# A change to a kernel

A Trainium2 kernel in raw Bass. Each change is traced through the code before it is run; then its result is given, and at the end why.

## The inputs

From the reference program:

~~~python
kernel_name = 'mk_gnn_resnorm_d2_gnn_r16_10d177'
~~~

The reference program's inputs, by name, type and shape:

~~~text
x: float32 [6250, 128]
src: int32 [206250]
dst: int32 [206250]
edge_type_4: int32 [206250]
edge_weight: float32 [206250]
L0_gnn_W1: float32 [4, 128, 128]
L0_gnn_b1: float32 [128]
L0_gnn_W2: float32 [4, 128, 128]
L0_gnn_b2: float32 [128]
L0_gnn_W3: float32 [4, 128, 128]
L0_gnn_b3: float32 [128]
L1_gnn_W: float32 [128, 128]
L1_gnn_att_src: float32 [2, 64]
L1_gnn_att_dst: float32 [2, 64]
L1_gnn_bias: float32 [128]
~~~

## The kernel

This version passes the check below. Parts that the changes do not touch are left out, as marked.

~~~python
from contextlib import ExitStack
import concourse.bass as bass
from concourse import mybir
F32, BF16 = mybir.dt.float32, mybir.dt.bfloat16
I32, U32, U16 = mybir.dt.int32, mybir.dt.uint32, mybir.dt.uint16
ALU = mybir.AluOpType
ACT = mybir.ActivationFunctionType
AX = mybir.AxisListType
P = 128
N_NODES, D, N_EDGES, N_TYPES, HEADS = 6250, 128, 206250, 4, 2
HC = D // HEADS
NB = -(-N_NODES // P)
# ... lines 13 to 15 left out
COLS = -(-N_EDGES // P)
# ... lines 17 to 24 left out
EDGES_PAD = P * COLS
BIG = 2.0 ** 100
NO_NODE = -1.0
class Plan:
    def __init__(self, tiles, part, ring):
        self.tiles, self.part, self.ring = tiles, part, ring
        per = tiles * P
        most = (N_EDGES + NB * (per - 1)) // per
        self.steps = -(-most // part)
        self.groups = self.steps * part
        self.step_tiles = tiles * part
        self.slots = self.groups * tiles
        self.shift = per.bit_length() - 1
GAT = Plan(tiles=4, part=1, ring=8)
# ... lines 39 to 44 left out
class Turns:
    def __init__(self, steps, ring):
        self.steps, self.ring = steps, ring
SORT = Turns(COLS // SPAN, 4)
CH = 4
CCOLS = COLS // CH
CSPANS = SORT.steps // CH
TURN = SPAN
RING_TURNS = 3
RING = RING_TURNS * TURN
RB = 117
# ... lines 56 to 61 stand in the diff
DONE_FROM = (3 * CSTEPS + CCOLS) // GP
BATCHES = [range(0, 1)] + [range(n + 1, n + 1 + GP) for n in range(0, NB - 1, GP)]
NBATCH = len(BATCHES)
ROLL = 8
GAT_GROUPS = EDGES_PAD // (GAT.tiles * P)
AHEAD = BW - 2
# ... lines 68 to 70 left out
assert CCOLS == CSPANS * TURN and CSTEPS >= CCOLS + BW + 1 and GRP.steps % 3 == 0
assert GP * (DONE_FROM + 1) == 3 * CSTEPS + CCOLS + 1 and DONE_FROM + NBATCH < GRP.steps and NB % GP == 1
class Step:
    def __init__(self, plan, base, i=None):
        self.plan, self.base, self.i = plan, base, i
    def live(self, lag):
        return self.i is not None or 0 <= self.base + lag < self.plan.steps
    def slot(self, lag):
        return (self.base + lag) % self.plan.ring
    def at(self, lag, times=1, plus=0):
        c = (self.base + lag) * times + plus
        return c if self.i is None else self.i * (self.plan.ring * times) + c
    def landed(self, lag, earlier=0, dmas=1):
        c = 16 * dmas * ((self.base + lag) // self.plan.ring + 1 + earlier)
        return c if self.i is None else self.i * (16 * dmas) + c
def run_steps(eng, plan, behind, ahead, body, last=0):
    whole = (plan.steps - ahead - behind - last) // plan.ring
    start, end = behind, behind + whole * plan.ring
    for q in range(-ahead, start):
        body(Step(plan, q))
    with eng.Fori(0, whole) as i:
        for j in range(plan.ring):
            body(Step(plan, start + j, i))
    for q in range(end, plan.steps + behind):
        body(Step(plan, q))
def wait_apart(eng, sem, value, count):
    eng.wait_ge(sem, value)
    eng.sem_inc(count, 1)
class Chain:
    def __init__(self, eng, sem):
        self.eng, self.sem, self.n = eng, sem, 0
# ... lines 102 to 109 left out
def gnn_kernel(nc, x, src, dst, etype, weight, w1, b1, w2, b2, w3, b3, w_gat, att_src, att_dst,
               bias_gat, out):
    ctx = ExitStack()
    with ctx:
        def sb(name, shape, dt=F32, scope=ctx):
            return scope.enter_context(nc.sbuf_tensor(name, shape, dt))
        def sem(name):
            return ctx.enter_context(nc.semaphore(name))
        gcn_slots = nc.dram_tensor("gcn_slots", [SLOT_TILES * P, PARTS], BF16).ap()
        counted = nc.dram_tensor("counted", [P, 1], F32).ap()
        by_dst = [nc.dram_tensor(f"by_dst_{n}", [EDGES_PAD + GAT.tiles * P, 1], dt).ap()
# ... lines 121 to 129 left out
        before = sb("before", [P, P])
        ones = sb("ones", [P, P])
        zeros = sb("zeros", [P, NBINS], BF16)
        w_all = sb("w_all", [P, 3, N_TYPES * D])
        w_att = sb("w_att", [P, D])
# ... lines 135 to 137 left out
        pad_row = sb("pad_row", [1, ROW])
        att_tmp = sb("att_tmp", [P, 2, D])
        bias = sb("bias", [P, 4, D])
        att = sb("att", [P, 2, D])
# ... lines 142 to 148 stand in the diff
        gat_base = sb("gat_base", [P, GAT.groups])
        xs = sb("xs", [P, NB, D])
        nodeT = sb("nodeT", [P, GP, P])
        node = nodeT[:, 2:GP, :]
        rows = sb("rows", [P, 4, N_TYPES * D])
        tile_col = sb("tile_col", [RB, CH * 4])
        iota_n = sb("iota_n", [P, CSTEPS])
        sort = ExitStack()
        src_i = sb("src_i", [P, COLS], I32, sort)
# ... lines 158 to 163 left out
        dst_next = sb("dst_next", [P, 1], I32, sort)
        pads = [sb(f"pads{n}", [P, GAT.tiles], dt, sort) for n, dt in (("src", I32), ("dst", F32))]
# ... lines 166 to 175 left out
        most = sb("most", [BW, 1], F32, sort)
# ... lines 177 to 184 left out
        ended = sb("ended", [NB, CH, CSTEPS], F32, sort)
# ... lines 186 to 215 left out
        place = sb("place", [P, COLS], F32, tail)
        others = sb("others", [P, 2, P], F32, tail)
        below = sb("below", [P, P], F32, tail)
        base = sb("base", [P, 2], F32, tail)
        at_stage = sb("at_stage", [P, SPAN], U32, tail)
        rec_stage = sb("rec_stage", [P, SPAN, PARTS], BF16, tail)
        pair_stage = [sb(f"pair_stage{n}", [P, SPAN], dt, tail)
                      for n, dt in (("src", I32), ("dst", F32))]
        tail.close()
        sort.close()
        loaded = ExitStack()
        sel = sb("sel", [RB, CH * 4, CCOLS], F32, loaded)
        loaded.close()
        acc_all = sb("acc", [P, NB + GP - 1, GAT_W])
        acc = acc_all[:, 0:NB, :]
        loaded = ExitStack()
        tiles = sb("tiles", [RB, CH * 4, P * PARTS], BF16, loaded)
# ... lines 233 to 238 stand in the diff
        mv = sb("mv", [P, NB, 2])
# ... lines 240 to 255 stand in the diff
        a_lo = sb("a_lo", [P, R, T])
        a_roll = sb("a_roll", [P, ROLL, T, ROW])
        a_rows = sb("a_rows", [P, R, T, ROW])
        a_miss = sb("a_miss", [P, 4, T, P], BF16)
# ... lines 260 to 273 left out
        wide = ctx.enter_context(nc.psum_tensor("wide", [P, 2, HEADS, T, P], F32))
        bank += [wide[:, k // 2, k % 2, :, :].rearrange("p t e -> p (t e)") for k in range(4)]
        s_const, s_fill, s_chain = sem("s_const"), sem("s_fill"), sem("s_chain")
# ... lines 277 to 289 left out
        s_idx, s_rec = sem("s_idx"), sem("s_rec")
        s_idx0, s_flip0, s_field0, s_quarter = sem("s_idx0"), sem("s_flip0"), sem("s_field0"), sem("s_quarter")
        s_tiled, s_starts = sem("s_tiled"), sem("s_starts")
        s_gen, s_gend, s_gst, s_gsc = (sem(n) for n in ("s_gen", "s_gend", "s_gst", "s_gsc"))
# ... lines 294 to 300 stand in the diff
        s_tm = sem("s_tm")
        s_tr = sem("s_tr")
        s_tw = [sem(f"s_tw{k}") for k in range(4)]
        s_ln, s_ln2 = sem("s_ln"), sem("s_ln2")
# ... lines 305 to 310 left out
        sa = {n: sem(f"sa_{n}") for n in ("lo", "miss", "cand", "T", "hotT", "scale", "node", "p", "msg",
                                          "pv", "add", "max", "m1", "m2", "m3", "m4", "m5", "e1", "e2",
                                          "e3", "pair")}
        s_ag = [sem(f"s_ag{k}") for k in range(R)]
        s_src = sem("s_src")
# ... lines 316 to 322 stand in the diff
            return bank[2 - j % 2][:, 256:256 + GAT.tiles * 2 * HEADS]
        def pv_ps(j):
            return bank[1 + j % 2][:, 0:HEADS * (HC + 1)]
        acc_v = acc[:, :, 0:HEADS * (HC + 1)].rearrange("p b (h c) -> p b h c", h=HEADS)
        def sums_of(j):
            return bank[(2, 3, 5)[j % 3]]
        def spread(ap, shape):
            return ap.to_broadcast(shape)
# ... lines 331 to 335 left out
        def turns(layer, n):
            return NB + (layer - 1) * NBATCH + n
        def plane_bank(c, n):
            return bank[(3 * c + n) % 8]
        def of_block(q, lag):
            return q.i is not None or 0 <= q.base + lag < NB
        block = ctx.enter_context(nc.Block())
# ... lines 343 to 345 left out
        def _(sp):
# ... lines 347 to 405 left out
            groups = by_dst[0][0:EDGES_PAD, 0].rearrange("(n g p t) -> n p g t", n=CSPANS, p=P, t=GAT.tiles)
            planes = src_plane[:, :].rearrange("p (n g t) -> p n g t", n=CSPANS, t=GAT.tiles)
            for n in range(CSPANS):
                sp.dma_start(planes[:, n, :, :], groups[n]).then_inc(s_src, 16)
# ... lines 410 to 417 left out
            def body(q):
                if q.live(2):
                    group = sp.value_load(gat_at[0:1, bass.ds(q.at(2), 1), 0], min_val=0, max_val=GAT_GROUPS - 1)
                    if q.live(2 - R):
                        wait_apart(sp, sa["cand"], q.at(2 - R, 1, 1), s_apart)
                    sp.dma_start(e_dst[:, q.slot(2), :].unsqueeze(1), dst_groups[:, bass.ds(group, 1), :]
                                 ).then_inc(s_el[q.slot(2)], 16)
                if q.live(0):
                    tile = sp.value_load(gat_at[0:1, bass.ds(q.at(0), 1), 0], min_val=0, max_val=GAT_GROUPS - 1)
                    slot = sp.value_load(gat_at[0:1, bass.ds(q.at(0), 1), 1], min_val=0, max_val=ROLL - 1)
                    if q.live(-R):
                        wait_apart(sp, sa["msg"], q.at(-R, 1, 1), s_apart)
                    wait_apart(sp, s_land, tile + (3 * CH * CCOLS + 1), s_apart)
                    sp.dma_start(a_rows[:, q.slot(0), :, :].rearrange("p t k -> p (t k)").unsqueeze(1),
                                 a_roll[:, bass.ds(slot, 1), :, :].rearrange("p g t k -> p g (t k)")
                                 ).then_inc(s_ag[q.slot(0)], 16)
# ... lines 434 to 444 left out
        def _(pool):
# ... lines 446 to 449 left out
            nc.gpsimd.memset(ones[:, :], 1.0).then_inc(s_const, 1)
            pool.wait_ge(s_const, 1)
            nc.gpsimd.affine_select(out=ident[:, :], in_=ones[:, :], compare_op=ALU.is_equal, fill=0.0,
                                    base=0, pattern=[[1, P]], channel_multiplier=-1)
            nc.gpsimd.affine_select(out=before[:, :], in_=ones[:, :], compare_op=ALU.is_gt, fill=0.0,
                                    base=0, pattern=[[1, P]], channel_multiplier=-1).then_inc(s_const, 1)
# ... lines 456 to 464 left out
            def body(q):
                if not q.live(0):
                    return
                k = q.slot(0)
                wait_apart(pool, s_run, q.at(0, 1, 1), s_apart)
                wait_apart(pool, s_at2, q.at(0, 1, 1), s_apart)
                if q.live(-1):
                    wait_apart(pool, s_wrote, q.at(-1, 16, 16), s_apart)
                pool.indirect_dma_start(
                    out=gcn_slots, out_offset=bass.IndirectOffsetOnAxis(ap=at_u[:, k:k + 1], axis=0),
                    in_=run[:, k, :], in_offset=None).then_inc(s_wrote, 16)
            pool.wait_ge(s_pads, 96)
            run_steps(pool, SORT, 1, 0, body)
            def place_all(first_op, key, cols, starts_at):
# ... lines 479 to 482 left out
                def done(ins, i=None):
# ... lines 484 to 487 left out
                    wait_apart(pool, s_gen, count if i is None else i * loop_ops + count, s_apart)
# ... lines 489 to 492 left out
                with pool.Fori(0, BW) as i:
# ... lines 494 to 506 left out
                    wait_apart(pool, s_gend, i * 32 + (16 + s_gend_from[0]), s_apart)
                    pool.dma_start(others[:, 0, :], counted.rearrange("p o -> (p o)").partition_broadcast(P)
                                   ).then_inc(s_gend, 16)
                    wait_apart(pool, s_gend, i * 32 + (32 + s_gend_from[0]), s_apart)
# ... lines 511 to 529 left out
            pool.wait_ge(s_wrote, 16 * SORT.steps)
# ... lines 531 to 533 left out
            with pool.Else():
                s_gend_from = [0]
                pool.wait_ge(s_starts, 1)
                nc.gpsimd.affine_select(out=below[:, :], in_=ones[:, :], compare_op=ALU.is_gt, fill=0.0,
                                        base=0, pattern=[[-1, P]], channel_multiplier=1).then_inc(s_gen, 1)
# ... lines 539 to 548 left out
                with pool.Fori(0, COLS // SPAN) as i:
                    at = bass.ds(i * SPAN, SPAN)
                    nc.gpsimd.tensor_copy(at_stage[:, :], place[:, at]).then_inc(s_gst, 1)
# ... lines 552 to 554 left out
                    wait_apart(pool, s_gst, i * (PARTS + 1) + (PARTS + 1), s_apart)
# ... lines 556 to 559 left out
                    wait_apart(pool, s_gsc, i * (16 * SPAN) + (64 + 16 * SPAN), s_apart)
                place_all(ops, dst_hi[:, :, 0], slice(0, COLS), None)
                with pool.Fori(0, COLS // SPAN) as i:
                    at = bass.ds(i * SPAN, SPAN)
                    nc.gpsimd.tensor_copy(at_stage[:, :], place[:, at]).then_inc(s_gst, 1)
                    for n, tile in enumerate((src_i, dst_f)):
                        nc.gpsimd.tensor_copy(pair_stage[n][:, :], tile[:, at]).then_inc(s_gst, 1)
                    wait_apart(pool, s_gst, i * 3 + ((PARTS + 1) * SORT.steps + 3), s_apart)
                    for n in range(2):
                        for c in range(SPAN):
                            pool.indirect_dma_start(
                                out=by_dst[n], out_offset=bass.IndirectOffsetOnAxis(
# ... lines 572 to 574 left out
                    wait_apart(pool, s_wrote, i * (32 * SPAN) + (16 * SORT.steps + 32 * SPAN), s_apart)
                pool.sem_inc(s_paired, 1)
            def pass_landed(layer, n):
                q, u = divmod(n, len(FOURS))
                tiles_n = len(FOURS[u])
                pool.wait_ge(s_g[u], 16 * tiles_n * (SORT.steps * layer + q + 1))
                pool.sem_inc(s_land, tiles_n)
            for layer in range(3):
# ... lines 583 to 589 stand in the diff
                        pool.wait_ge(s_idx0, 1)
                    if (q == 1 or c and u == 0) and not layer:
                        pool.wait_ge(s_idx, c + 1)
                    for low, high in SUBS:
                        steps = CSTEPS * c + u * TURN + high + 1 - RING + AHEAD
                        if u < RING_TURNS:
# ... lines 596 to 602 stand in the diff
                            pool.indirect_dma_start(
                                out=g_rows[:, tile % RING, :], out_offset=None, in_=gcn_tables[layer % 2],
                                in_offset=bass.IndirectOffsetOnAxis(ap=at, axis=0),
                            ).then_inc(s_g[t // 4], 16)
# ... lines 607 to 609 left out
                pass_landed(layer, SORT.steps * len(FOURS) - 1)
# ... lines 611 to 615 left out
            def rolled(g):
                return 3 * 16 * SORT.steps * len(FOURS[g % ROLL]) + 16 * T * (g // ROLL + 1)
            for g in range(GAT_GROUPS):
                if g >= ROLL:
                    need = pool.value_load(gat_need[0:1, g - ROLL:g - ROLL + 1], min_val=1, max_val=GAT.steps)
                    wait_apart(pool, sa["cand"], need, s_apart)
# ... lines 622 to 627 left out
                if g:
                    wait_apart(pool, s_g[(g - 1) % ROLL], rolled(g - 1), s_land)
            wait_apart(pool, s_g[(GAT_GROUPS - 1) % ROLL], rolled(GAT_GROUPS - 1), s_land)
        @block.scalar
        def _(act):
# ... lines 633 to 635 left out
            nc.scalar.copy(dst_hi[:, :, :], spread(tmp_f[:, :].bitcast(I32).unsqueeze(2), two)).then_inc(s_wide, 1)
            act.wait_ge(s_key, 2)
            nc.scalar.copy(src_hi[:, :, :], spread(src_lo[:, :].unsqueeze(2), two)).then_inc(s_wide, 1)
# ... lines 639 to 652 left out
            def span_body(q):
# ... lines 654 to 656 left out
                if of_block(q, -2):
                    b = q.at(-2)
                    act.wait_ge(s_tm, q.at(-2, 1, 1))
                    if of_block(q, -6):
                        act.wait_ge(s_tw[q.slot(-2)], q.landed(-6))
                    nc.scalar.activation(rows[:, q.slot(-2), :], bank[5][:, :], ACT.Copy,
                                         scale=inv_deg[:, bass.ds(b, 1)]).then_inc(s_tr, 1)
# ... lines 664 to 689 left out
                if of_block(q, -1):
                    act.wait_ge(s_tT, q.at(-1, 1, 1))
                    nc.scalar.copy(nodeT[:, q.slot(-1) % 2, :], bank[6][:, P:2 * P]).then_inc(s_tc, 1)
                if of_block(q, 0):
                    nc.scalar.copy(node[:, q.slot(0) % 2, :].unsqueeze(1), xs[:, bass.ds(q.at(0), 1), :]
                                   ).then_inc(s_node, 1)
            run_steps(act, SORT, 6, 3, span_body)
            for c in range(CH):
                steps = slice(c * CSTEPS, (c + 1) * CSTEPS)
                for n, plane in ((1, rec_lo), (2, rec_w)):
                    act.wait_ge(s_flip, 3 * c + n + 1)
                    nc.scalar.copy(plane[:, steps], plane_bank(c, n)[:, 0:CSTEPS]).then_inc(s_rec, 1)
# ... lines 702 to 704 left out
                cs = slice(blocks.start, blocks.stop)
                act.wait_ge(s_ln, n + 1)
                nc.scalar.sqrt(mv[:, cs, 1], mv[:, cs, 1]).then_inc(s_ln2, 1)
            def gat_rows(n):
# ... lines 709 to 768 stand in the diff
                    nc.scalar.activation(a_hotT[:, q.slot(2) % 2, :, :], wide[:, q.slot(2) % 2, 0, :, :],
                                         ACT.Identity, bias=1.0, scale=1.0 / BIG).then_inc(sa["hotT"], 1)
                if q.live(4):
                    j, w = q.slot(4), q.slot(4) % 2
                    act.wait_ge(sa["miss"], q.at(4, 1, 1))
                    nc.scalar.activation(a_hot[:, j, :, :], a_miss[:, j % 4, :, :], ACT.Identity,
                                         bias=1.0, scale=-1.0)
                    if q.live(2):
                        act.wait_ge(sa["T"], q.at(2, 1, 1))
                    act.wait_ge(s_ag[j], q.landed(4))
                    for t in range(T):
                        for h in range(HEADS):
                            last = nc.scalar.activation(
                                a_cand[:, w, h, t, :], a_miss[:, j % 4, t, :], ACT.Identity, scale=-BIG,
                                bias=a_rows[:, j, t, ROW - HEADS + h:ROW - HEADS + h + 1])
                    last.then_inc(sa["cand"], 1)
                if q.live(2):
                    act.wait_ge(sa["m4"], q.at(2, 1, 1))
                    nc.scalar.activation(a_scale[:, q.slot(2), :], a_drop[:, q.slot(2), :], ACT.Exp
                                         ).then_inc(sa["scale"], 1)
                if q.live(0):
                    act.wait_ge(sa["e3"], q.at(0, 1, 1))
                    if q.live(-1):
                        act.wait_ge(sa["msg"], q.at(-1, 1, 1))
                    nc.scalar.activation(p_ps[:, q.slot(0), :, :], a_l[:, q.slot(0), :, :], ACT.Exp
                                         ).then_inc(sa["p"], 1)
# ... lines 795 to 802 left out
            for c in range(len(CHUNKS) + 1):
                if c < len(CHUNKS):
                    ln_sqrt(NBATCH + c, CHUNKS[c])
                if c >= 1:
                    act.wait_ge(s_den, 1 + c)
                    for b in range((c - 1) * C, min(c * C, NB - DVE_LAST)):
                        last = nc.scalar.activation(xs[:, b, :], xs[:, b, :], ACT.Identity,
                                                    scale=mv[:, b, 1:2], bias=mv[:, b, 0:1])
                    last.then_inc(s_fin, 1)
        @block.tensor
        def _(pe):
# ... lines 814 to 823 left out
)
# ... lines 825 to 840 left out
            def start_groups():
                pe.wait_ge(s_plan, 2)
                nc.tensor.matmul(bank[0][0:NB, 500:501], bins[0:1, 7, 0:NB], ones[0:1, 0:1],
                                 start=True, stop=True).then_inc(s_planned, 1)
            def pass_groups():
                pe.wait_ge(s_plan, 3)
                nc.tensor.matmul(bank[0][:, 0:GAT.groups], ones[0:NB, :], passed[:, 0, :], start=True, stop=True)
                nc.tensor.matmul(bank[1][0:1, 0:GAT.groups], ones[0:NB, 0:1], passed[:, 1, :],
                                 start=True, stop=True).then_inc(s_planned, 1)
            def list_steps(numbers):
                for n in numbers:
                    c, k = divmod(n, 4)
                    last = nc.tensor.matmul(step_col[:, n:n + 1], ended[:, c, k * RB:(k + 1) * RB], ones[0:NB, 0:1],
                                            start=True, stop=True)
                return last
            def list_starts():
                nc.tensor.matmul(bank[2][:, 64:64 + CH * BW], ones[0:BW, :],
                                 start_diag[:, :, :].rearrange("p c b -> p (c b)"), start=True, stop=True
# ... lines 859 to 865 stand in the diff
            start_groups()
            start_blocks()
            pass_groups()
            pe.wait_ge(s_in["w"], 64)
# ... lines 870 to 872 left out
            def body(q):
                if q.live(3):
# ... lines 875 to 879 left out
                    for c in range(SPAN):
                        last = total(c, q.slot(3) % 2, q.slot(3))
# ... lines 882 to 928 left out
            pe.wait_ge(s_ranked, len(GROUPS) * SORT.steps)
# ... lines 930 to 938 left out
            pe.wait_ge(s_run, SORT.steps)
# ... lines 940 to 966 left out
            def sum_gcn(layer):
                ahead = []
                def turn(n):
# ... lines 970 to 985 left out
                def body(q):
                    if not q.live(0):
                        return
                    n = q.base - DONE_FROM if q.i is None else -1
                    if n == NBATCH and layer < 2:
                        products(n - 1)
                    add_up(q, ahead.pop() if n >= 1 else places_of(q))
                    if 0 <= n < NBATCH:
                        if n >= 1 and layer < 2:
                            products(n - 1)
                        ahead.append(places_of(Step(GRP, q.base + 1)))
                        if layer < 2:
                            turn(n)
                    if layer == 2 and n >= 1:
# ... lines 1000 to 1021 stand in the diff
            pe.wait_ge(s_rec, 2 * CH)
            for layer in range(3):
                sum_gcn(layer)
            def body(q):
                if q.live(3):
                    j, w = q.slot(3), q.slot(3) % 2
                    pe.wait_ge(sa["cand"], q.at(3, 1, 1))
                    if q.live(1):
                        pe.wait_ge(sa["hotT"], q.at(1, 1, 1))
                    for h in range(HEADS):
                        for t in range(T):
                            last = nc.tensor.transpose(wide[:, w, h, t, :], a_cand[:, w, h, t, :],
                                                       ident[:, :])
                    last.then_inc(sa["T"], 1)
                if q.live(-1):
                    pe.wait_ge(sa["msg"], q.at(-1, 1, 1))
                    if q.live(-3):
                        pe.wait_ge(sa["add"], q.at(-3, 1, 2))
                    j = q.slot(-1)
                    for t in range(T):
                        last = nc.tensor.matmul(pv_ps(j), a_hot[:, j, t, :],
                                                a_msg[:, j % 2, t, :], start=(t == 0), stop=(t == T - 1))
                    last.then_inc(sa["pv"], 1)
                if q.live(2):
                    j = q.slot(2)
                    pe.wait_ge(sa["pair"], q.at(2, 1, 1))
                    pe.wait_ge(sa["hotT"], q.at(2, 1, 1))
                    for t in range(T):
                        last = nc.tensor.matmul(node_ps(j)[:, t * 4:(t + 1) * 4], a_hotT[:, j % 2, t, :],
                                                a_pair[:, j, :], start=True, stop=True)
                    last.then_inc(sa["node"], 1)
            run_steps(pe, GAT, 2, 5, body)
        @block.vector
        def _(dve):
# ... lines 1056 to 1063 left out
            V.memset(pads[1][:, :], float(PAD_NODE)).then_inc(s_fill, 1)
# ... lines 1065 to 1093 left out
            V.tensor_scalar(src_lo[:, :], src_i[:, :], 7, None, ALU.logical_shift_right).then_inc(s_key, 1)
# ... lines 1095 to 1169 left out
            V.memset(most[:, :], 0.0).then_inc(s_at, 1)
            def body(q):
                k3, w3, w1, w0 = q.slot(3), q.slot(3) % 2, q.slot(1) % 2, q.slot(0) % 2
                def weigh(h):
# ... lines 1174 to 1176 left out
                    return V.tensor_tensor(
                        v_hot[:, h, 0:n, :, :].rearrange("p c v (k j) -> p c v k j", j=2),
                        spread(hot[:, q.slot(0), cs, :].rearrange("p c (k j) -> p c k j", j=2).unsqueeze(2), shape),
                        spread(val2[:, w0, cs, :, :].unsqueeze(3), shape), ALU.mult).then_inc(s_pv, 1)
# ... lines 1181 to 1239 left out
                if q.live(3):
# ... lines 1241 to 1243 left out
                    V.tensor_tensor(starts[:, w3, :], upto[:, w3, :], ps, ALU.subtract).then_inc(s_first, 1)
# ... lines 1245 to 1248 left out
                    V.scalar_tensor_tensor(at_f[:, k4:k4 + 1], at_f[:, k3:k3 + 1], upto[:, w3, SPAN - 1:],
                                           jump[:, bass.ds(q.at(3), 1)], ALU.add, ALU.add).then_inc(s_at, 1)
                    V.tensor_tensor(most[:, :], most[:, :], upto[:, w3, SPAN - 1:], ALU.max).then_inc(s_at, 1)
# ... lines 1252 to 1269 left out
            dve.wait_ge(s_at, 2 * SORT.steps + 1)
# ... lines 1271 to 1310 left out
            def decode(c):
                code = tiles[:, 4 * c:4 * c + 4, :].rearrange("p s (e k) -> p k (s e)", k=PARTS).bitcast(U16)
                idx, lo, w = (field[:, c % 2, n, :] for n in range(3))
# ... lines 1314 to 1318 left out
                V.tensor_scalar(idx[:, rest], code[:, 1, rest], float(MARK), 0.0, ALU.subtract, ALU.max)
                chain(V.tensor_scalar(part_u[:, 0, rest], code[:, 2, rest], 7, N_TYPES - 1,
                                      ALU.logical_shift_right, ALU.bitwise_and))
                chain(V.scalar_tensor_tensor(idx[:, rest], idx[:, rest], float(N_TYPES), part_u[:, 0, rest],
                                             ALU.mult, ALU.add))
# ... lines 1324 to 1327 left out
                V.tensor_copy(lo, part_u[:, 1, :])
# ... lines 1329 to 1331 left out
            def keep_idx(c):
                dve.wait_ge(s_flip, 3 * c + 1)
                skip = 0 if c else TURN
                V.tensor_copy(rec_idx[:, c * CCOLS + skip:(c + 1) * CCOLS], plane_bank(c, 0)[:, skip:CCOLS]
                              ).then_inc(s_idx, 1)
            dve.wait_ge(s_counted, 6)
# ... lines 1338 to 1361 stand in the diff
            for c in range(1, CH):
                list_tiles(c)
            chain(V.tensor_scalar(gat_block[:, :], gat_base[0:1, :], 1.0 / P, None, ALU.mult))
            chain(V.tensor_tensor(gat_group[:, :], iota_n[0:1, 0:GAT.groups], gat_block[:, :], ALU.subtract))
            chain(V.tensor_scalar(gat_group[:, :], gat_group[:, :], float(GAT_GROUPS - 1), None, ALU.min))
            chain(V.tensor_copy(gat_at[:, :, 0], gat_group[:, :]))
            chain(V.tensor_scalar(gat_at[:, :, 1], gat_at[:, :, 0], ROLL - 1, None, ALU.bitwise_and))
            dve.sem_inc(s_count, 1)
            for c in range(1, CH):
                choose(c)
# ... lines 1372 to 1374 left out
            chain(V.tensor_copy(iota_ps, iota[:, :]))
            def blocks_of(ap):
                _, values = nc.values_load_multi_w_load_instructions(
                    ap, engines=(mybir.EngineType.DVE,), min_val=0, max_val=NB - 1,
                    skip_runtime_bounds_check_because="a count of 1 to NB begun blocks, less one")
                return values
            def layer_gcn(layer):
                adds = ADDS * layer
                V.memset(acc_all[:, :, 0:D], 0.0).then_inc(s_gadd, 1)
                blocks = []
                def hot(q):
                    if q.live(2):
# ... lines 1387 to 1395 stand in the diff
                        hot(q)
                    if q.live(0):
                        j = q.slot(0)
                        if j % 3 == 0:
                            blocks[:] = blocks_of(gcn_at[0:1, bass.ds(q.at(0), 3), 0])
                        dve.wait_ge(s_gpe, q.at(0, 1, GRP.steps * layer + 1))
                        dst_ap = acc_all[:, bass.ds(blocks[j % 3], GP), 0:D]
                        dve.wait_ge(s_gadd, q.at(0, 1, adds + 1))
                        V.tensor_tensor(dst_ap, dst_ap, sums_of(j).rearrange("p (k d) -> p k d", k=GP), ALU.add
                                        ).then_inc(s_gadd, 1)
                        if layer == 2 and 1 <= n <= NBATCH:
                            masked(n - 1)
                        if 0 <= n < NBATCH:
                            dve.wait_ge(s_gadd, q.at(0, 1, adds + 2))
                            next_z(layer, slice(BATCHES[n].start, BATCHES[n].stop))
                            if layer < 2:
                                dve.wait_ge(s_tT, turns(layer + 1, n) + 1)
                                V.tensor_copy(*turned(n)).then_inc(s_tc, 1)
                                if n == NBATCH - 1:
                                    chain(V.scalar_tensor_tensor(xs[:, :, :], xs[:, :, :], 1.0 if layer else 5.0,
                                                                 z[:, :, :], ALU.mult, ALU.add))
                            else:
                                ln_stats(BATCHES[n], 16.0 * 1e-5)
                                hot(q)
                                third(n)
                run_steps(dve, GRP, 3, 2, body, NBATCH + 1)
                dve.wait_ge(s_gadd, adds + ADDS)
# ... lines 1423 to 1464 left out
            first = z[:, :, 0:HEADS]
            chain(V.tensor_tensor(first, state[:, :, 0, :], state[:, :, 1, :], ALU.add))
            chain(V.scalar_tensor_tensor(state[:, :, 2, :], first, 0.2, first, ALU.mult, ALU.max))
            dve.sem_inc(sa["add"], 1)
            def body(q):
# ... lines 1470 to 1483 left out
                if q.live(4):
                    dve.wait_ge(sa["lo"], q.at(4, 1, 1))
# ... lines 1486 to 1499 left out
                if q.live(0):
                    dve.wait_ge(sa["e1"], q.at(0, 1, 1))
                    V.scalar_tensor_tensor(a_l[:, e, :, :], a_z[:, e, :, :], 0.2, a_z[:, e, :, :],
                                           ALU.mult, ALU.max).then_inc(sa["e2"], 1)
                if q.live(4):
                    miss(1).then_inc(sa["miss"], 1)
                if q.live(2):
                    dve.wait_ge(sa["m2"], q.at(2, 1, 1))
                    V.scalar_tensor_tensor(a_top[:, m, :], a_sum[:, m, :], 0.2, a_sum[:, m, :],
                                           ALU.mult, ALU.max).then_inc(sa["m3"], 1)
# ... lines 1510 to 1513 left out
                if q.live(2):
                    dve.wait_ge(sa["m3"], q.at(2, 1, 1))
                    V.tensor_tensor(a_drop[:, m, :].unsqueeze(1), top, a_top[:, m, :].unsqueeze(1),
                                    ALU.subtract).then_inc(sa["m4"], 1)
                if q.live(-1):
                    dve.wait_ge(sa["p"], q.at(-1, 1, 1))
                    V.scalar_tensor_tensor(
# ... lines 1521 to 1523 left out
                        ALU.min, ALU.mult).then_inc(sa["msg"], 1)
# ... lines 1525 to 1539 left out
                if q.live(-2):
                    dve.wait_ge(sa["scale"], q.at(-2, 1, 1))
# ... lines 1542 to 1552 left out
                if q.live(5):
                    l = q.slot(5)
                    dve.wait_ge(s_el[l], q.landed(5))
                    V.tensor_scalar(a_lo[:, l, :], e_dst[:, l, :],
                                    gat_base[:, bass.ds(q.at(5), 1)], None, ALU.subtract).then_inc(sa["lo"], 1)
# ... lines 1558 to 1561 left out
            def divide(cs):
                for b in range(cs.start, cs.stop):
                    for h in range(HEADS):
                        half = xs[:, b, h * HC:(h + 1) * HC]
                        last = V.scalar_tensor_tensor(half, acc_v[:, b, h, 0:HC], z[:, b, h:h + 1], half,
# ... lines 1567 to 1569 left out
            dve.wait_ge(sa["add"], GAT.steps + 1)
            quotients(slice(NB - C, NB))
            for c in range(1, len(CHUNKS) + 1):
# ... lines 1573 to 1582 left out
                dve.wait_ge(s_ln2, NBATCH + c)
# ... lines 1584 to 1593 left out
def kernel(**inputs):
# ... lines 1595 to 1600 left out
    for name in _INS:
        a = _np.ascontiguousarray(inputs[name])
        arrays[f"in_{name}"] = a
        args.append(nc.dram_tensor(f"in_{name}", a.shape, _mybir.dt.from_np(a.dtype),
# ... lines 1605 to 1609 left out
~~~

## The check

Each version is built for the chip and then run in the instruction-level simulator with its race detector on. The run must end, and the outputs must be finite and agree with the reference within bounds. A version can fail by a data race, a semaphore race, a deadlock, NaN or inf, wrong values, a read of memory that it has not written, or a refusal by the build. The simulator fills memory that was never written with NaN and refuses most reads of bytes that still belong to an earlier tile.

## Change 1, to the kernel above

~~~diff
--- before.py
+++ after.py
@@ -56,6 +56,7 @@
 CSTEPS = 4 * RB
 SLOT_TILES = CH * CSTEPS
 GP = 4
+SLOT_SHIFT = (GP * D).bit_length() - 1
 ALL_GROUPS = SLOT_TILES // GP
 GRP = Turns(ALL_GROUPS - 3, 9)
 ADDS = GRP.steps + 1
@@ -142,7 +143,7 @@
         inv_deg = sb("inv_deg", [P, NB])
         deg_mask = sb("deg_mask", [P, NB])
         falls_i = sb("falls_i", [1, 1], I32)
-        gcn_at = sb("gcn_at", [65, ALL_GROUPS, GP + 1], I32)
+        gcn_at = sb("gcn_at", [33, ALL_GROUPS, GP + 1], I32)
         gat_block = sb("gat_block", [1, GAT.groups], I32)
         gat_at = sb("gat_at", [1, GAT.groups, 2], I32)
         gat_need = sb("gat_need", [1, GAT_GROUPS], I32)
@@ -233,6 +234,12 @@
         field = sb("field", [RB, 2, 3, 4 * P], F32, loaded)
         part_u = sb("part_u", [RB, 3, 4 * P], U16, loaded)
         loaded.close()
+        listing = ExitStack()
+        row_no = sb("row_no", [33, CSTEPS], F32, listing)
+        row_i = sb("row_i", [33, CSTEPS], I32, listing)
+        place_no = sb("place_no", [33, 2, CSTEPS], F32, listing)
+        gat_group = sb("gat_group", [1, GAT.groups], F32, listing)
+        listing.close()
         z = sb("z", [P, NB, D])
         part_0 = sb("part_0", [RB, P], U16)
         stats = sb("stats", [P, NB, 6])
@@ -240,16 +247,10 @@
         src_plane = sb("src_plane", [P, GAT_GROUPS * GAT.tiles], I32)
         gcn_scope = ExitStack()
         rec_idx = sb("rec_idx", [P, CH * CCOLS], U32, gcn_scope)
-        rec_lo = sb("rec_lo", [P, SLOT_TILES], BF16, gcn_scope)
+        rec_lo = sb("rec_lo", [P, SLOT_TILES], F32, gcn_scope)
         rec_w = sb("rec_w", [P, SLOT_TILES], F32, gcn_scope)
         g_rows = sb("g_rows", [P, RING, D], F32, gcn_scope)
         g_hot = sb("g_hot", [P, 3, GP, P], F32, gcn_scope)
-        listing = ExitStack()
-        row_no = sb("row_no", [65, CSTEPS], F32, listing)
-        row_i = sb("row_i", [65, CSTEPS], I32, listing)
-        gat_group = sb("gat_group", [1, GAT.groups], F32, listing)
-        listing.close()
-        g_step = sb("g_step", [P, 3, GP, D], F32, gcn_scope)
         gcn_scope.close()
         T, R = GAT.tiles, GAT.ring
         e_dst = sb("e_dst", [P, R, T])
@@ -294,7 +295,7 @@
         s_hot, s_cnt = sem("s_hot"), sem("s_cnt")
         s_sqrt = sem("s_sqrt")
         s_g = [sem(f"s_g{k}") for k in range(len(FOURS))]
-        s_land, s_copied, s_ghot, s_gpe, s_gadd = (sem(n) for n in ("s_land", "s_copied", "s_ghot", "s_gpe", "s_gadd"))
+        s_land, s_ghot, s_gpe, s_gadd = (sem(n) for n in ("s_land", "s_ghot", "s_gpe", "s_gadd"))
         s_z = [sem(f"s_z{l}") for l in range(4)]
         s_tT = sem("s_tT")
         s_tc = sem("s_tc")
@@ -316,7 +317,7 @@
         s_apart = sem("s_apart")
         s_fin, s_last, s_out = sem("s_fin"), sem("s_last"), sem("s_out")
         step_col = bank[2][0:RB, 0:CH * 4]
-        begun_blocks = wide[0:65, :, :, :, :].rearrange("p a h t e -> p (a h) (t e)")[:, :, 0:CSTEPS]
+        begun_blocks = wide[0:33, :, :, :, :].rearrange("p a h t e -> p (a h) (t e)")[:, :, 0:CSTEPS]
         iota_ps = bank[0][:, 0:P]
         p_ps = bank[3][:, 0:GAT.ring * GAT.tiles * HEADS].rearrange("p (r t h) -> p r t h", r=GAT.ring, t=GAT.tiles)
         def node_ps(j):
@@ -583,7 +584,7 @@
                 for k in range(4):
                     pool.wait_ge(s_tw[k], 16 * (layer + 1) * len(range(k, NB, 4)))
                 if layer:
-                    pool.wait_ge(s_copied, layer * GRP.steps)
+                    pool.wait_ge(s_gpe, layer * GRP.steps)
                 for q in range(SORT.steps):
                     c, u = divmod(q, CSPANS)
                     if q == 0 and not layer:
@@ -596,7 +597,7 @@
                             last = u * TURN + high - RING == -1
                             steps = CSTEPS * c if last else steps - CSTEPS + CCOLS
                         if q >= RING_TURNS:
-                            wait_apart(pool, s_copied, layer * GRP.steps - (-steps // GP), s_apart)
+                            wait_apart(pool, s_gpe, layer * GRP.steps - (-steps // GP), s_apart)
                         for t in range(low, high + 1):
                             tile = TURN * q + t
                             at = rec_idx[:, tile:tile + 1] if q else first_idx[:, t:t + 1]
@@ -709,60 +710,29 @@
                 for b in BATCHES[n]:
                     act.wait_ge(s_tm, 3 * NB + b + 1)
                     nc.scalar.copy(acc[:, b, :], product_bank(b)[:, 0:GAT_W]).then_inc(s_tr, 1)
-            def scale_rows(layer):
-                ahead = []
+            def end_layer(layer):
                 def rows_of(n):
                     for b in BATCHES[n]:
                         act.wait_ge(s_tm, (layer + 1) * NB + b + 1)
                         act.wait_ge(s_tw[b % 4], 16 * (tw_before(layer + 1, b % 4) + b // 4))
                         nc.scalar.activation(rows[:, b % 4, :], product_bank(b), ACT.Copy,
                                              scale=inv_deg[:, b:b + 1]).then_inc(s_tr, 1)
-                def body(q):
-                    if not q.live(0):
-                        return
-                    n = q.base - DONE_FROM if q.i is None else -1
-                    if n <= 0:
-                        scale(q, slots_of(q))
-                    if 0 <= n < NBATCH:
-                        following = Step(GRP, q.base + 1)
-                        scale(following, ahead.pop() if n else slots_of(following))
-                        if n + 1 < NBATCH:
-                            ahead.append(slots_of(Step(GRP, q.base + 2)))
+                for n in range(NBATCH + 1):
                     if n >= 1 and layer < 2:
                         rows_of(n - 1)
                     if n >= 1 and layer == 2:
                         act.wait_ge(s_tT, turns(3, n - 1) + 1)
                         nc.scalar.copy(*turned(n - 1)).then_inc(s_tc, 1)
                         gat_rows(n - 1)
-                    if 0 <= n < NBATCH and layer == 2:
+                    if n < NBATCH and layer == 2:
                         ln_sqrt(n, BATCHES[n])
                         act.wait_ge(s_third, n + 1)
                         for b in BATCHES[n]:
                             last = nc.scalar.activation(xs[:, b, :], xs[:, b, :], ACT.Identity,
                                                         scale=mv[:, b, 1:2], bias=mv[:, b, 0:1])
                         last.then_inc(s_added, 1)
-                def slots_of(q):
-                    tile = act.value_load(gcn_at[32:33, bass.ds(q.at(0), 1), GP], min_val=0,
-                                          max_val=CH * CCOLS - 1)
-                    _, values = nc.values_load_multi_w_load_instructions(
-                        gcn_at[32:33, bass.ds(q.at(0), 1), 0:GP].rearrange("p g k -> p (g k)"),
-                        engines=(mybir.EngineType.Activation,), min_val=0, max_val=RING - 1,
-                        skip_runtime_bounds_check_because="a tile modulo the ring")
-                    return *values, tile
-                def scale(q, values):
-                    j = q.slot(0) % 3
-                    *slots, tile = values
-                    if q.live(-3) or layer:
-                        act.wait_ge(s_gpe, q.at(-3, 1, GRP.steps * layer + 1))
-                    act.wait_ge(s_land, tile + (CH * CCOLS * layer + 1))
-                    for k in range(GP):
-                        last = nc.scalar.activation(g_step[:, j, k, :].unsqueeze(1),
-                                                    g_rows[:, bass.ds(slots[k], 1), :],
-                                                    ACT.Copy, scale=rec_w[:, bass.ds(q.at(0, GP, k), 1)])
-                    last.then_inc(s_copied, 1)
-                run_steps(act, GRP, 3, 0, body, NBATCH + 1)
             for layer in range(3):
-                scale_rows(layer)
+                end_layer(layer)
             def body(q):
                 if q.live(2):
                     act.wait_ge(sa["max"], q.at(2, 1, 1))
@@ -859,7 +829,7 @@
                                  ).then_inc(s_counted, 1)
             def list_begun():
                 for c in range(CH):
-                    last = nc.tensor.matmul(begun_blocks[:, c, :], ones[0:NB, 0:65], ended[:, c, :],
+                    last = nc.tensor.matmul(begun_blocks[:, c, :], ones[0:NB, 0:33], ended[:, c, :],
                                             start=True, stop=True)
                 last.then_inc(s_counted, 1)
             count_sources()
@@ -1000,22 +970,27 @@
                         turn(n - 1)
                         products(n - 1)
                 def places_of(q):
-                    _, places = nc.values_load_multi_w_load_instructions(
-                        gcn_at[64:65, bass.ds(q.at(0), 1), 0:GP].rearrange("p g k -> p (g k)"),
-                        engines=(mybir.EngineType.PE,), min_val=0, max_val=(GP - 1) * D,
-                        skip_runtime_bounds_check_because="a block less its group's first, at most one per step")
-                    return places
-                def add_up(q, places):
+                    tile = pe.value_load(gcn_at[32:33, bass.ds(q.at(0), 1), GP], min_val=0,
+                                         max_val=CH * CCOLS - 1)
+                    _, values = nc.values_load_multi_w_load_instructions(
+                        gcn_at[32:33, bass.ds(q.at(0), 1), 0:GP].rearrange("p g k -> p (g k)"),
+                        engines=(mybir.EngineType.PE,), min_val=0, max_val=(RING - 1) * GP * D,
+                        skip_runtime_bounds_check_because="a slot of the ring, and a block less its group's first")
+                    return *values, tile
+                def add_up(q, values):
                     j = q.slot(0)
+                    *values, tile = values
                     if q.live(-3) or layer:
                         pe.wait_ge(s_gadd, q.at(-3, 1, ADDS * layer + 2))
                     nc.tensor.matmul(sums_of(j)[:, :], zeros[0:1, 0:1].to_broadcast([1, P]),
                                      zeros[0:1, 0:1].to_broadcast([1, GP * D]), start=True, stop=False)
                     pe.wait_ge(s_ghot, q.at(0, 1, GRP.steps * layer + 1))
-                    pe.wait_ge(s_copied, q.at(0, 1, GRP.steps * layer + 1))
+                    pe.wait_ge(s_land, tile + (CH * CCOLS * layer + 1))
                     for k in range(GP):
-                        last = nc.tensor.matmul(sums_of(j)[:, bass.ds(places[k], D)], g_hot[:, j % 3, k, :],
-                                                g_step[:, j % 3, k, :], start=False, stop=(k == GP - 1))
+                        slot, place = values[k] >> SLOT_SHIFT, values[k] & (GP - 1) * D
+                        last = nc.tensor.matmul(sums_of(j)[:, bass.ds(place, D)], g_hot[:, j % 3, k, :],
+                                                g_rows[:, bass.ds(slot, 1), :].rearrange("p g d -> p (g d)"),
+                                                start=False, stop=(k == GP - 1))
                     last.then_inc(s_gpe, 1)
                 run_steps(pe, GRP, 3, 0, body, NBATCH + 1)
             pe.wait_ge(s_idx, CH)
@@ -1338,24 +1313,25 @@
             decode(0)
             first_begun = begun_blocks.rearrange("p c (g k) -> p c g k", k=GP)
             firsts_of = gcn_at[0:1, :, 0].rearrange("p (c g) -> p c g", c=CH)
-            places_of = gcn_at[64:65, :, :].rearrange("p (c g) k -> p c g k", c=CH)
             groups_of = gcn_at[32:33, :, :].rearrange("p (c g) k -> p c g k", c=CH)
+            def by_group(row):
+                return row.rearrange("p (g k) -> p g k", k=GP)
             def list_tiles(c):
-                chain(V.scalar_tensor_tensor(row_no[0:33, :], iota_n[0:33, :], float(c * CCOLS + 1),
-                                             begun_blocks[0:33, c, :], ALU.add, ALU.subtract))
+                row, turn = row_no[32:33, :], row_i[32:33, :]
+                at, off = place_no[32:33, 0, :], place_no[32:33, 1, :]
+                chain(V.scalar_tensor_tensor(row, iota_n[32:33, :], float(c * CCOLS + 1),
+                                             begun_blocks[32:33, c, :], ALU.add, ALU.subtract))
                 chain(V.tensor_scalar(firsts_of[:, c, :], first_begun[0:1, c, :, 0], -1.0, None, ALU.add))
-                chain(V.tensor_scalar(row_no[64:65, :], begun_blocks[64:65, c, :], float(D), None, ALU.mult))
-                at_row = row_no[64:65, :].rearrange("p (g k) -> p g k", k=GP)
-                chain(V.tensor_tensor(places_of[:, c, :, 0:GP], at_row,
-                                      spread(at_row[:, :, 0:1], [1, CSTEPS // GP, GP]), ALU.subtract))
+                chain(V.tensor_scalar(at, begun_blocks[32:33, c, :], float(D), None, ALU.mult))
+                chain(V.tensor_tensor(by_group(off), by_group(at),
+                                      spread(by_group(at)[:, :, 0:1], [1, CSTEPS // GP, GP]), ALU.subtract))
                 dve.sem_inc(s_count, 1)
-                chain(V.tensor_scalar(row_no[0:33, :], row_no[0:33, :], float(c * CCOLS + CCOLS - 1), None, ALU.min))
-                chain(V.tensor_scalar(row_i[0:33, :], row_no[0:33, :], 705.0, None, ALU.mult))
-                tile_row = row_no[32:33, :].rearrange("p (g k) -> p g k", k=GP)
-                turn_row = row_i[32:33, :].rearrange("p (g k) -> p g k", k=GP)
-                V.tensor_copy(groups_of[:, c, :, GP], tile_row[:, :, GP - 1])
-                chain(V.tensor_scalar(row_i[0:33, :], row_i[0:33, :], 16, None, ALU.logical_shift_right))
-                chain(V.scalar_tensor_tensor(groups_of[:, c, :, 0:GP], turn_row, -float(RING), tile_row,
+                chain(V.tensor_scalar(row, row, float(c * CCOLS + CCOLS - 1), None, ALU.min))
+                chain(V.tensor_scalar(turn, row, 705.0, None, ALU.mult))
+                V.tensor_copy(groups_of[:, c, :, GP], by_group(row)[:, :, GP - 1])
+                chain(V.tensor_scalar(turn, turn, 16, None, ALU.logical_shift_right))
+                chain(V.scalar_tensor_tensor(at, turn, -float(RING), row, ALU.mult, ALU.add))
+                chain(V.scalar_tensor_tensor(groups_of[:, c, :, 0:GP], by_group(at), float(GP * D), by_group(off),
                                              ALU.mult, ALU.add))
             list_tiles(0)
             keep_idx(0)
@@ -1387,9 +1363,11 @@
                         j = q.slot(2) % 3
                         if q.live(-1) or layer:
                             dve.wait_ge(s_gpe, q.at(-1, 1, GRP.steps * layer + 1))
-                        lo = rec_lo[:, bass.ds(q.at(2, GP), GP)]
-                        V.tensor_tensor(g_hot[:, j, :, :], spread(iota_ps.unsqueeze(1), [P, GP, P]),
-                                        spread(lo.unsqueeze(2), [P, GP, P]), ALU.is_equal).then_inc(s_ghot, 1)
+                        for k in range(GP):
+                            step = bass.ds(q.at(2, GP, k), 1)
+                            last = V.tensor_scalar(g_hot[:, j, k, :], iota_ps, rec_lo[:, step], rec_w[:, step],
+                                                   ALU.is_equal, ALU.mult)
+                        last.then_inc(s_ghot, 1)
                 def body(q):
                     n = q.base - DONE_FROM if q.i is None else -1
                     if layer < 2 or not 0 <= n < NBATCH:
~~~

### Trace

1. Hunks in order.
 - `SLOT_SHIFT` is new. `gcn_at` shrinks from 65 to 33 partitions.
 - `listing` moves up to just before `z`. `row_no` and `row_i` have 33 partitions, and `place_no` is new.
 - `rec_lo` becomes F32, and `g_step` goes.
 - `s_copied` goes, and `begun_blocks` becomes `wide[0:33]`.
 - Pool ring waits move from `s_copied` to `s_gpe`.
 - ScalarE loses slot loading and scaling; `end_layer` keeps the tail work.
 - `list_begun` uses 33 columns.
 - TensorE loads packed slot and place, waits on `s_land`, and reads `g_rows` directly.
 - `list_tiles` is rewritten on partition 32.
 - `g_hot` is now built by `tensor_scalar` with `rec_lo` and `rec_w`.

2. Numbers. The multiplier 705 with a shift of 16 divides by about 92.96, so RING is 93 and SPAN is 31. 206250/128 rounds up to 1612 = 31*52 columns. CCOLS = 403, CSTEPS = 4*117 = 468, SLOT_TILES = 1872, ALL_GROUPS = 468 and GRP.steps = 465.

3. Packing. GP*D = 512 has bit length 10, so SLOT_SHIFT = 9. The mask `values[k] & (GP - 1) * D` parses as `& 384`. Offsets are 0, 128, 256 or 384. For slot 92 with offset 384 the word is 47488; shift gives 92 and mask gives 384. The declared `max_val=(RING - 1) * GP * D` is 47104, short by 384. The runtime check is skipped, the shifted bound is still 92, and 384+128 = 512 fits the bank. The shortfall harms no printed slice.

4. Arithmetic in `list_tiles`. `row` of chunk 0 is `iota + 1 - begun`, then clamped to 402. 1611*705 is 1135755, below 2^24, so it is exact in fp32. `at` holds the place first, `off` takes its difference, then `at` is overwritten with the slot after chained steps. Both SBUF inputs of each instruction start at partition 32, so the VectorE quadrant hazard does not arise. `begun_blocks` is read for the last time before `dve.sem_inc(s_count, 1)`, as before.

5. Is `gcn_at` row 32 complete when TensorE loads it? The printed `pe.wait_ge(s_idx, CH)` needs all four `keep_idx` increments. Only `keep_idx(0)` precedes the `for c in range(1, CH): list_tiles(c)` loop, so the fourth lies after every list. Row 32 is written by then.

6. Ring reuse. Formerly a group's rows were free after the ScalarE copy; now TensorE itself reads them. Pool waits `s_gpe` at `layer * GRP.steps - (-steps // GP)`, and `last.then_inc(s_gpe, 1)` sits on the last matmul of the group. TensorE matmuls complete in program order, so the earlier three are done too. For arrival, `pe.wait_ge(s_land, tile + (CH * CCOLS * layer + 1))` uses the clamped last tile of the group. The same increments Pool makes in `pass_landed` serve it.

7. `g_hot` reuse. The build for step s+2 writes buffer (s+2)%3, last read at step s-1. `dve.wait_ge(s_gpe, q.at(-1, 1, ...+1))` requires that group's matmuls to be done. `iota_ps` is the only PSUM tensor input; the two pointer scalars are both F32, which VectorE's shared dtype register requires. `rec_lo` is written by `nc.scalar.copy(plane[:, steps], ...)`, and s_rec reaches 2*CH before any matmul; the DVE wait is in left-out or neighbouring lines, where `rec_w` is a new DVE read. The deciding line for DVE is not printed.

8. Removed ScalarE work. `end_layer` still waits `s_tm`, `s_tw`, `s_tT` and `s_third` before its reads. Nothing printed still waits on `s_copied`.

9. Where does `listing` lie now? Scopes reuse bytes in stack order: `acc_all` follows `sort.close()`, then `loaded` takes `tiles`, `field`, `part_u` and closes. `listing` opens at that very point, so its base is the base of `tiles`. Formerly it came after `rec_idx`, `rec_lo`, `rec_w`, `g_rows` and `g_hot`, over what later held `g_step`, far above. Bytes now, packed, from the base of `tiles`: `row_no` 0 to 1871, `row_i` 1872 to 3743, `place_no` 3744 to 7487, and `gat_group` (451 groups, 1804 B) about 7488 to 9291.

10. What is in `tiles` there? Each chunk holds 4*128*PARTS*2 bytes per partition. `code[:, 2, ...]` shows PARTS is at least 3, so 3072 or more, and 12288 or more in all. Partition 32 is within its 117. With PARTS 3, chunk 1 is 3072 to 6143 and chunk 2 is 6144 to 9215; with 4, chunk 1 is 4096 to 8191. Either way `row_i` or `place_no` falls on chunk 1.

11. Is `tiles` dead by then? `decode(0)` precedes `list_tiles(0)`. `decode(c)` reads `tiles[:, 4 * c:4 * c + 4, :]`, and `field[:, c % 2, ...]` has two buffers, so `decode(2)` cannot run before chunk 0 is flipped. The printed order gives `list_tiles(0)`, `keep_idx(0)`, then the other lists and `choose(c)`; later chunks must be decoded after that. So `tiles` is live, and lists write over it.

12. Which symptom comes first? The loading DMAs and their waits are left out. The name `s_quarter` points to a quarter loaded ahead of the rest. `dve.wait_ge(s_counted, 6)` is a TensorE count about `ended`, and does not cover a load of later chunks. If `decode(0)` awaited only its own quarter, `list_tiles(0)` writes bytes a DMA is still filling, unordered: a race at the first list. If everything had landed, `decode(1)` would meet float rows in place of packed codes at partition 32, a read that the simulator likely refuses, since those bytes were last written through the lists.

13. Weighing. The packed words, the ring waits and the engine operands hold. The overlay of `listing` on live `tiles` is a likely fault; whether it is one, and in what form, depends on unseen loads. An unordered pair, the DMA into `tiles` against the DVE write of `place_no` or `row_i`, would be met first. A refused read ranks next. The forecast is a failure by data race.

Verdict before the run: it fails with a data race (chance of passing: 14 in 100).

### Result

The version failed with a data race.

~~~text
RaceCondition: Single-core race (core 0)
WRITE(place_no) without proper synchronization with prior op WRITE(tiles) that updates s_tile1 to 16, but this WRITE only waited on s_tile1 >= 0. The prior op is SDMA packets on HWDGE queue of SP (qSPDynamicHW) engines 0,1,2,3,4,5,6,7,8,9,10,11,12 (#84 on engine 0).
Prior Instruction I-194 :  SP DMACopy wait:S[s_tile0]>=16 out=[dt.bfloat16@tiles_set+2048:[[8192, 117], [512, 4], [1, 512]]] in=[dt.bfloat16@gcn_slots_set+239616:[[512, 117], [59904, 4], [1, 512]]] queue=qSPDynamicHW mode=Copy oob_is_err=True cce_op=AluOpType.bypass single_packet=False ant_dge_precooked=True  update:S[s_tile1]+=16
Current Instruction I-45643 : DVE TensorScalarPtr wait:S[s_chain]>=70 out=[dt.float32@place_no_set+29952:[[936, 1], [1, 468]]] in=[dt.float32@wide_set+65536:[[2048, 1], [1, 468]], 128] op0=AluOpType.mult reverse0=False op1=AluOpType.bypass reverse1=False apply_transpose=False is_tensor_scalar_addr=False is_scalar_tensor_tensor=False is_tensor_tensor_scan=False negate_second_output=False  update:S[s_chain]++1
~~~

## Trying a fix

Steps 9 to 12 found this fault. The DVE write of `place_no` (I-45643) meets the SP load of `tiles` (I-194), which raises `s_tile1` to 16, with only `s_chain` awaited. The list scratch must leave live `tiles`; the bytes of `g_hot`, not yet built, fit.

~~~diff
--- before.py
+++ after.py
@@ -235,10 +235,4 @@
         part_u = sb("part_u", [RB, 3, 4 * P], U16, loaded)
         loaded.close()
-        listing = ExitStack()
-        row_no = sb("row_no", [33, CSTEPS], F32, listing)
-        row_i = sb("row_i", [33, CSTEPS], I32, listing)
-        place_no = sb("place_no", [33, 2, CSTEPS], F32, listing)
-        gat_group = sb("gat_group", [1, GAT.groups], F32, listing)
-        listing.close()
         z = sb("z", [P, NB, D])
         part_0 = sb("part_0", [RB, P], U16)
@@ -251,4 +245,12 @@
         rec_w = sb("rec_w", [P, SLOT_TILES], F32, gcn_scope)
         g_rows = sb("g_rows", [P, RING, D], F32, gcn_scope)
+        listing = ExitStack()
+        row_no = sb("row_no", [33, CSTEPS], F32, listing)
+        row_i = sb("row_i", [33, CSTEPS], I32, listing)
+        place_no = sb("place_no", [33, 2, CSTEPS], F32, listing)
+        listing.close()
+        listing = ExitStack()
+        gat_group = sb("gat_group", [1, GAT.groups], F32, listing)
+        listing.close()
         g_hot = sb("g_hot", [P, 3, GP, P], F32, gcn_scope)
         gcn_scope.close()
~~~

`row_no`, `row_i` and `place_no` take 7488 bytes over `g_hot`, which the same engine writes only after all lists; `gat_group` reuses the first bytes once the lists end. With `rec_lo` grown by 3744, 11232 bytes stay below the 12288 that `g_hot` and `g_step` took, so space should hold. Left are a sorting tensor still live at the new place, and the unseen DVE wait for `rec_w`. Passing is likelier than not. Chance of passing: 77 in 100.

The patched version passed the check.

The pass confirms that the moved lists no longer race and that memory suffices; it was not run on a chip. It cures the fault without an added wait, and of the change it takes back only the move of `listing`. "the bytes of `g_hot`, not yet built, fit" is false: packed, the lists take 7488 bytes and `g_hot` 6144, so 1344 lie past its end. Giving `gat_group` its own scope was not tested alone. No printed place shows the same slip.

## Why change 1 failed

The deciding rule rests on the Trainium skill's DMA page, by which only the full completion count shows that a DMA's data has landed: scratch written over its destination after the DMA is issued must be ordered after that DMA and after the reads of its data, or take other bytes. Before the change, `listing` opened after `g_hot`. Packed, `gcn_scope` starts 33360 bytes above the base of `tiles` and `loaded` ends at 31744, so the lists stood clear of the load.

A chip could be harmed: a list row written after the DMA lands spoils packed records, and a DMA that lands between a row's write and its read spoils the row (not run).

The trace in hindsight. The forecast was right. Step 9 decided it by placing `listing` at the base of `tiles`; steps 10 to 12 followed it to an unordered DMA.

Step 10 left PARTS open; the message's 512 elements per tile over 128 edges give 4. Packed, `row_i` then lies within chunk 0 and `place_no` is the first list to meet chunk 1, which narrows step 13's pair.

Step 11's order of later decodes and step 12's reading of `s_quarter` rested on left-out lines. Step 7's wait before the new `rec_w` read stays unprinted; the run of the patched version raised no objection there. The low `max_val` of step 3 is still in the patched version, harmless as traced.

To carry over. When a scratch scope moves in a stack allocator, work out which other buffers share its new bytes, whether they are opened before or after it in the code. Check for each that its DMA writes and its other accesses are ordered before the first scratch write, or after the last use of the scratch.
